# A change to a kernel

A Trainium2 kernel in raw Bass. Each change is traced through the code before it is run; then its result is given, and at the end why.

## The inputs

The reference program's inputs, by name, type and shape:

~~~text
x: float32 [50000, 64]
src: int32 [50000]
dst: int32 [50000]
edge_attr_32: float32 [50000, 32]
edge_weight: float32 [50000]
L1_gnn_eps: float32 [1]
L1_gnn_self_W0: float32 [64, 128]
L1_gnn_self_b0: float32 [128]
L1_gnn_self_g0: float32 [128]
L1_gnn_self_beta0: float32 [128]
L1_gnn_self_W1: float32 [128, 64]
L1_gnn_self_b1: float32 [64]
L1_gnn_self_g1: float32 [64]
L1_gnn_self_beta1: float32 [64]
L1_gnn_msg_W0: float32 [96, 128]
L1_gnn_msg_b0: float32 [128]
L1_gnn_msg_g0: float32 [128]
L1_gnn_msg_beta0: float32 [128]
L1_gnn_msg_W1: float32 [128, 64]
L1_gnn_msg_b1: float32 [64]
L1_gnn_msg_g1: float32 [64]
L1_gnn_msg_beta1: float32 [64]
L1_gnn_node_W0: float32 [64, 128]
L1_gnn_node_b0: float32 [128]
L1_gnn_node_g0: float32 [128]
L1_gnn_node_beta0: float32 [128]
L1_gnn_node_W1: float32 [128, 64]
L1_gnn_node_b1: float32 [64]
L1_gnn_node_g1: float32 [64]
L1_gnn_node_beta1: float32 [64]
~~~

## The kernel

This version passes the check below. Parts that the changes do not touch are left out, as marked.

~~~python
import numpy as np
import concourse.bass as bass
from concourse import mybir
from contextlib import ExitStack
N = 50000
E = 50000
D = 64
DE = 32
H = 128
P = 128
T = 392
NP = P * T
FULL = N // T
REST = N - FULL * T
# ... lines 15 to 23 left out
ALPHA = 0.1
XD = D + 1
BIG = 1 << 22
Q = 4
ROUNDS = T // Q
NROUNDS = ROUNDS // 2
TAILS = REST // (2 * Q)
assert REST % (2 * Q) == 0
LEAD_M, LEAD_N = 8, 9
NS = 2
# ... lines 34 to 39 stand in the diff
def build_program(nc, A, out):
    fp32, i32 = mybir.dt.float32, mybir.dt.int32
    ALU, ACT, AX = mybir.AluOpType, mybir.ActivationFunctionType, mybir.AxisListType
    OFF = bass.IndirectOffsetOnAxis
    ds = bass.ds
    def dram(name, shape, dt=fp32):
        return nc.dram_tensor(name, shape, dt).ap()
    xa = dram("xa", [NP, XD])
# ... lines 48 to 62 left out
    xa_g, x1_g, ea_g = grid(xa), grid(x1), grid(edge_attr)
    run_g = [grid(t[0:NP, :]) for t in run_sums]
    msg_g, agg_g = grid(msg_sums[0:NP, :]), grid(aggr_src[0:NP, :])
    xa_flat = xa.rearrange("n (d o) -> (n d) o", o=1)
    out_g = out[0:FULL * T, :].rearrange("(p t) d -> p t d", t=T)
    ctx = ExitStack()
    with ctx:
        ctx.enter_context(nc.allow_non_contiguous_dma(reason="a column of indices beside the rows, and the partitions' next ids"))
        def sb(name, shape, dt=fp32):
            return ctx.enter_context(nc.sbuf_tensor(name, shape, dt))
        def pb(name, shape, dt=fp32):
            return ctx.enter_context(nc.psum_tensor(name, shape, dt))
# ... lines 75 to 88 left out
        before = sb("before", [P, U])
# ... lines 90 to 103 left out
        ident = sb("ident", [P, P])
# ... lines 105 to 114 left out
        got = [sb(f"got{b}", [P, U, XD]) for b in range(2)]
        idx = [sb(f"idx{b}", [P, U], i32) for b in range(2)]
        idx_out = [sb(f"idx_out{b}", [P, U], i32) for b in range(2)]
        sums = [sb(f"sums{b}", [P, U, D]) for b in range(2)]
        c_mean = sb("c_mean", [P, U])
        c_sq = sb("c_sq", [P, U])
# ... lines 121 to 127 stand in the diff
        b1 = {m: sb(f"b1_{m}", [1, D]) for m in MLPS}
        c0 = {m: sb(f"c0_{m}", [P, D]) for m in MLPS}
        g1 = {m: sb(f"g1_{m}", [P, D]) for m in MLPS}
        beta1 = {m: sb(f"beta1_{m}", [P, D]) for m in MLPS}
        eps1 = sb("eps1", [P, 1])
        arena = xw[:, :, :].rearrange("p t d -> p (t d)")
        used = [0]
        def carve(*shape):
            size = int(np.prod(shape))
            a = arena[:, used[0]:used[0] + size]
            used[0] += size
            if len(shape) == 2:
                a = a.rearrange("p (a b) -> p a b", b=shape[1])
            return a
        xrow = [carve(U, D) for _ in range(2)]
        x_in = [[carve(Q, D + DE), carve(Q, D + DE)] for _ in range(2)]
        xt = [carve(Q * P) for _ in range(NS)]
        ht, sq = ([[carve(Q * P) for _ in range(NS)] for _ in range(2)] for _ in range(2))
        u, usq = ([carve(NS * Q, D) for _ in range(2)] for _ in range(2))
        msq, v1, v1c, sd1, rs1, mn, v2, sd2, rs2 = (carve(NS * Q) for _ in range(9))
# ... lines 148 to 151 left out
        e_agg, e_got, e_x1, e_x, e_y, e_sq, e_out = ([carve(NS * Q, D) for _ in range(2)] for _ in range(7))
# ... lines 153 to 160 left out
        ps_a = ps[0:NS]
        QW = D + 2
        def bank(s, b):
            return ps[NS + NS * b + s]
        def output(s, b):
            return bank(s, b)[:, 0:Q * QW].rearrange("p (q w) -> p q w", w=QW)
        ps_eq, ps_sum = ps[6], ps[7]
        names = """const_pads const_zeros const_all prep ids_ready zrow_ready graph_ready in_loaded weights_loaded
            weights_mm weights_ready row_col_ready xa_ready copied ids_written lp_slots_ready eq_before_ps before_done before_kept
            add_rows_written nodes_loaded node_rows_written scaled0 scaled scanned carry_ps carry_ready carry_added
            c_step c_act t_done xt_ready h_done ht_ready msq_ready v1_ready v1c_ready sq_ready q_done sd_ready rs_ready scaled_u u_ready
            relu_ready mean_sum centred usq_ready var_ready sd2_ready rs2_ready normed gained out_ready
            eq_ps eq_ready dsum_ps dsum_ready adds_done e_ready e_res f_sum f_cen f_sq f_var f_sd
            f_rs f_out src_slot_ready pool_passed pe_passed sp_passed out_freed""".split()
        (const_pads, const_zeros, const_all, prep, ids_ready, zrow_ready, graph_ready, in_loaded, weights_loaded,
         weights_mm, weights_ready, row_col_ready, xa_ready, copied, ids_written, lp_slots_ready, eq_before_ps, before_done, before_kept,
         add_rows_written, nodes_loaded, node_rows_written, scaled0, scaled, scanned, carry_ps, carry_ready,
         carry_added, c_step, c_act, t_done, xt_ready, h_done, ht_ready, msq_ready, v1_ready, v1c_ready, sq_ready, q_done, sd_ready,
         rs_ready, scaled_u, u_ready, relu_ready, mean_sum, centred, usq_ready, var_ready, sd2_ready,
         rs2_ready, normed, gained, out_ready, eq_ps, eq_ready, dsum_ps, dsum_ready, adds_done, e_ready,
# ... lines 181 to 191 stand in the diff
        def per_step(eng, body):
            with eng.Fori(0, (K_STEPS - 2) // 2) as pair:
                body(2 * pair + 1, 0, 1)
                body(2 * pair + 2, 1, 0)
            body(K_STEPS - 1, 0, 1)
        LAST = 1
# ... lines 198 to 206 left out
        def live(x, total):
            return not isinstance(x, int) or 0 <= x < total
        def later(x, by):
            return not isinstance(x, int) or x >= by
        SELF = (0, ("self", "self"), NROUNDS)
        MSG = (NS * NROUNDS, ("msg", "msg"), ROUNDS)
        NODE = (NS * (NROUNDS + ROUNDS), ("node", "node"), NROUNDS)
        def items(net, x):
            before, names, total = net
            if live(x, total):
                for s, m in enumerate(names):
                    yield s, m, before + len(names) * x + s + 1
        def both(net, x):
# ... lines 220 to 227 stand in the diff
            if value is not None:
                eng.wait_ge(signal, value)
        S_TAIL, M_TAIL, N_TAIL = 4, ADD_LAG, 4
        def norm_and_self(eng, body):
            for c in range(SELF_R):
                body(0, c, None, 0)
# ... lines 234 to 241 left out
            for r in range((PAIRS - 1) * SELF_R, NROUNDS + S_TAIL):
                body(None, r - (PAIRS - 1) * SELF_R, r, r % 2)
        def bc(a, n):
            return a.unsqueeze(2).to_broadcast([P, a.shape[1], n])
        def rows(a, q):
            return a.unsqueeze(1).to_broadcast([P, q, a.shape[1]])
        @block.sync
        def _(sp):
            sp.wait_ge(const_pads, 3)
            for t, a in ((src_t, A["src"]), (dst_t, A["dst"]), (weight, A["edge_weight"])):
                sp.dma_start(t[0:FULL, 0:T], a[0:FULL * T].rearrange("(p t) -> p t", t=T)).then_inc(in_loaded, 16)
                sp.dma_start(t[FULL:FULL + 1, 0:REST], a[FULL * T:N].rearrange("(p t) -> p t", p=1)).then_inc(in_loaded, 16)
            sp.dma_start(dst_t[0:FULL - 1, T:T + 1],
                         A["dst"][T:FULL * T].rearrange("(p t) -> p t", t=T)[:, 0:1]).then_inc(in_loaded, 16)
            sp.dma_start(dst_t[FULL - 1:FULL, T:T + 1],
                         A["dst"][FULL * T:FULL * T + 1].rearrange("(p t) -> p t", p=1)).then_inc(in_loaded, 16)
            sp.wait_ge(zrow_ready, 1)
            sp.dma_start(xa_g[:, :, D:XD].bitcast(i32), node_row_t[:, :].unsqueeze(2)).then_inc(row_col_ready, 16)
            sp.wait_ge(const_zeros, 1)
            sp.dma_start(xa[N:N + P, 0:D], zeros[:, 0:D]).then_inc(xa_ready, 16)
# ... lines 262 to 269 stand in the diff
            sp.dma_start(line(src_vals), src_f[:, :]).then_inc(ids_written, 16)
# ... lines 271 to 276 stand in the diff
            sp.dma_start(edge_attr[N + P:NP, :], zeros[0:NP - N - P, 0:DE]).then_inc(copied, 16)
            for b in range(2):
                sp.wait_ge(lp_written[b], 16 * U * PAIRS)
            sp.dma_start(node_row_t[:, :].unsqueeze(2), xa_g[:, :, D:XD].bitcast(i32)).then_inc(nodes_loaded, 16)
            sp.wait_ge(nodes_loaded, 16)
            sp.dma_start(line(node_rows), node_row_t[:, :]).then_inc(node_rows_written, 16)
# ... lines 283 to 293 left out
            def pass0_out(i, b):
                store_sums(0, 0, i, b)
                sp.wait_ge(scaled0, 3 * (2 * i + b) + 1)
                sp.sem_inc(sp_passed, 1)
# ... lines 298 to 329 left out
            def norm_part(i, c):
                if c == 0 and later(i, 1):
                    sp.wait_ge(x1_stored[0], 16 * i)
                    sp.sem_inc(sp_passed, 1)
                if c == 1:
                    if live(i + 1, PAIRS):
# ... lines 336 to 339 left out
                if c == 3 and later(i, 1):
                    sp.wait_ge(x1_stored[1], 16 * i)
                    sp.sem_inc(sp_passed, 1)
                if c == 4:
                    store_x1(i, 0)
                    if live(i + 1, PAIRS):
                        load_x(i + 1, 0)
                        fill_idx(K_STEPS, i + 1, 1, node_rows)
            def self_round(r, b):
                if live(r, NROUNDS):
                    if later(r, 2):
                        sp.wait_ge(t_done, NS * (r - 1))
                    sp.sem_inc(sp_passed, 1)
                    sp.dma_start(e_x[b], x1_g[:, ds(NS * Q * r, NS * Q), :]).then_inc(self_loaded[b], 16)
                y = r - 4
                if live(y, NROUNDS):
                    sp.wait_ge(out_ready, NS * (y + 1))
                    sp.dma_start(agg_g[:, ds(NS * Q * y, NS * Q), :], e_y[b]).then_inc(self_stored[b], 16)
            def msg_round(r, b):
                if live(r, ROUNDS):
# ... lines 360 to 363 left out
                    if later(r, 2):
                        sp.wait_ge(t_done, MSG[0] + NS * (r - 1))
                    for t in range(2):
                        sp.dma_start(x_in[b][t][:, :, D:D + DE], ea_g[:, ds(r * Q, Q), :]).then_inc(m_rows[b], 16)
                y = r - 3
                if live(y, ROUNDS):
# ... lines 370 to 374 left out
                if live(y, ROUNDS):
                    if later(y, 2):
                        sp.wait_ge(adds_done, 16 * Q * (y - 1))
                        sp.sem_inc(sp_passed, 1)
                    sp.dma_start(m_add[o][:, :], line(add_rows)[:, ds(y * Q, Q)]).then_inc(m_add_loaded[o], 16)
                y = r - 5
                if live(y, ROUNDS):
# ... lines 382 to 386 left out
            def norm_self_round(i, c, r, b):
                if i is not None:
# ... lines 389 to 398 left out
                if r is not None:
# ... lines 400 to 405 left out
            def node_round(r, b):
                if live(r, NROUNDS):
                    if later(r, 2):
                        sp.wait_ge(e_ready, r - 1)
# ... lines 410 to 413 left out
                if live(y, NROUNDS):
# ... lines 415 to 418 left out
                if live(y, NROUNDS):
# ... lines 420 to 422 left out
            def node_tail(y, b):
                sp.dma_start(out[ds(FULL * T + NS * Q * y, NS * Q), :].rearrange("(o q) d -> o q d", o=1),
                             e_out[b][FULL:FULL + 1]).then_inc(tail_stored[b], 16)
            def free_out(y, b, tails):
                if live(y, NROUNDS):
                    sp.wait_ge(out_stored[b], 16 * (y - b + 2))
                    sp.sem_inc(sp_passed, 1)
                    if tails:
                        sp.wait_ge(tail_stored[b], 8 * (y - b + 2))
                    sp.sem_inc(out_freed, 1)
            def with_tail(r, b):
                node_round(r, b)
                if live(r - 6, TAILS):
                    node_tail(r - 6, b)
                free_out(r - 7, 1 - b, live(r - 7, TAILS))
# ... lines 438 to 450 left out
            for b in range(2):
                sp.wait_ge(tail_stored[b], 16 * ((TAILS + 1 - b) // 2))
            with sp.Fori(0, (NROUNDS - first) // 2) as k:
                for b in range(2):
                    without_tail(2 * k + first + b, (first + b) % 2)
            for r in range(first + (NROUNDS - first) // 2 * 2, NROUNDS + 6):
                without_tail(r, r % 2)
            for b in range(2):
                sp.wait_ge(out_stored[b], 16 * 2 * ((NROUNDS + 1 - b) // 2))
        @block.gpsimd
        def _(pool):
# ... lines 462 to 469 left out
            nc.gpsimd.memset(ident[:, :], 0.0).then_inc(const_all, 1)
            nc.gpsimd.memset(ones[:, :], 1.0).then_inc(const_all, 1)
            nc.gpsimd.memset(mean_h[:, :], 1.0 / H).then_inc(const_all, 1)
# ... lines 473 to 476 left out
            nc.gpsimd.affine_select(out=ident[:, :], in_=ident[:, :], compare_op=ALU.not_equal, fill=1.0,
# ... lines 478 to 482 left out
            def passed():
                pool.sem_inc(pool_passed, 1)
# ... lines 485 to 500 left out
            def end_of_pass(s, table):
# ... lines 502 to 506 left out
                pool.indirect_dma_start(table, OFF(ap=fix_row[:, 0:1], axis=0), carry[:, :], None,
                                        compute_op=ALU.add).then_inc(carry_added, 16)
                pool.wait_ge(carry_added, 16 * (s + 1))
                passed()
            def one_pass(table, width, s):
                for b in range(2):
                    gather_group(table, width, s, 0, b)
                with pool.Fori(1, PAIRS) as i:
# ... lines 515 to 521 stand in the diff
            pool.wait_ge(copied, 16 * (4 + 3))
            end_of_pass(0, run_sums[0][:, :])
            def one_step(s, source, target):
                one_pass(run_sums[source][:, :], D, s)
                end_of_pass(s, run_sums[target][:, :])
            per_step(pool, one_step)
# ... lines 528 to 536 left out
            def msg_round(r, b):
                y = r - ADD_LAG
                o = (b - ADD_LAG) % 2
                if live(r, ROUNDS):
                    pool.wait_ge(m_idx[b], 16 * (r - b + 2))
                    if later(r, 2):
                        pool.wait_ge(t_done, MSG[0] + NS * (r - 1))
                    passed()
                for t in range(Q):
                    if live(r, ROUNDS):
                        pool.indirect_dma_start(x_in[b][0][:, t, 0:D], None, x1[:, :],
                                                OFF(ap=m_src[b][:, t:t + 1], axis=0)).then_inc(m_got[b], 16)
                        pool.indirect_dma_start(x_in[b][1][:, t, 0:D], None, x1[:, :],
                                                OFF(ap=m_dst[b][:, t:t + 1], axis=0)).then_inc(m_got[b], 16)
                    if live(y, ROUNDS):
                        pool.wait_ge(dsum_ready, y + 1)
                        pool.wait_ge(m_add_loaded[o], 8 * (y - o + 2))
                        if isinstance(y, int) and y == 0 and t == 0:
                            for h in range(2):
                                pool.wait_ge(self_stored[h], 16 * ((NROUNDS + 1 - h) // 2))
# ... lines 557 to 559 left out
                        pool.indirect_dma_start(aggr_src[:, :], OFF(ap=m_add[o][:, t:t + 1], axis=0),
                                                dsum[o][:, t, :], None, compute_op=ALU.add).then_inc(adds_done, 16)
# ... lines 562 to 565 left out
            pool.indirect_dma_start(msg_sums[:, :], OFF(ap=fix_row[:, 0:1], axis=0), carry[:, :], None,
                                    compute_op=ALU.add).then_inc(carry_added, 16)
            pool.wait_ge(carry_added, 16 * (K_STEPS + 1))
            def node_gathers(r, b):
                pool.wait_ge(e_idx_loaded[b], 8 * (r - b + 2))
                if later(r, 2):
                    pool.wait_ge(e_ready, r - 1)
                passed()
                for t in range(NS * Q):
                    pool.indirect_dma_start(e_got[b][:, t, :], None, msg_sums[:, :],
                                            OFF(ap=e_idx[b][:, t:t + 1], axis=0)).then_inc(e_gathered[b], 16)
            rounds(pool, NROUNDS, LEAD_N, 0, node_gathers)
        @block.scalar
# ... lines 579 to 585 stand in the diff
                act.dma_start(b1[m][:, :], w["b1"].unsqueeze(0)).then_inc(weights_loaded, 16)
                act.dma_start(g1[m][:, :], w["g1"].partition_broadcast(P)).then_inc(weights_loaded, 16)
                act.dma_start(beta1[m][:, :], w["beta1"].partition_broadcast(P)).then_inc(weights_loaded, 16)
            act.dma_start(eps1[:, :], A["L1_gnn_eps"].partition_broadcast(P)).then_inc(weights_loaded, 16)
            act.wait_ge(const_all, 12)
            act.wait_ge(weights_ready, 1)
            def scaled_x(i, b):
                act.wait_ge(x_loaded[b], 16 * (i + 1))
                nc.scalar.activation(xrow[b], xrow[b], ACT.Copy, scale=1.0 + ALPHA).then_inc(c_act, 1)
            def norm_squares(i, b):
                act.wait_ge(c_step, C_OPS * (2 * i + b) + 4)
                nc.scalar.activation(xrow[b], sums[b][:, :, :], ACT.Square).then_inc(c_act, 1)
# ... lines 598 to 600 left out
            def norm_part(i, c):
                if i is None:
# ... lines 603 to 606 left out
                    norm_squares(i, 0)
                if c == 3:
                    norm_dev(i, 0)
                    scaled_x(i, 1)
                if c == 5:
                    norm_squares(i, 1)
# ... lines 613 to 622 stand in the diff
                    wait_old(act, q_done, since(net, x, n, 2))
                    nc.scalar.activation(ht[b][s], bank(s, b)[:, :], ACT.Relu, bias=cols[m][:, 0:1]).then_inc(ht_ready, 1)
            def squares(net, x, b):
                for s, m, n in items(net, x):
                    act.wait_ge(ht_ready, n)
                    nc.scalar.activation(sq[b][s], ht[b][s], ACT.Square).then_inc(sq_ready, 1)
            def mean_squares(net, x, b):
# ... lines 630 to 636 stand in the diff
                    wait_old(act, rs_ready, since(net, x, n, 1))
                    nc.scalar.activation(sd1, v1c, ACT.Sqrt, bias=eps_mlp[:, 0:1]).then_inc(sd_ready, NS)
            def relu(net, x, b):
                for m, n in both(net, x):
                    act.wait_ge(u_ready, n)
                    nc.scalar.activation(u[b], u[b], ACT.Relu).then_inc(relu_ready, NS)
            def u_squares(net, x, b):
                for m, n in both(net, x):
                    act.wait_ge(centred, n)
                    wait_old(act, var_ready, since(net, x, n, 2))
                    nc.scalar.activation(usq[b], u[b], ACT.Square).then_inc(usq_ready, NS)
            def u_dev(net, x):
                for m, n in both(net, x):
                    act.wait_ge(var_ready, n)
                    wait_old(act, rs2_ready, since(net, x, n, 1))
                    nc.scalar.activation(sd2, v2, ACT.Sqrt, bias=eps_mlp[:, 0:1], scale=1.0 / D).then_inc(sd2_ready, NS)
            def msg_sum(y, b):
                if live(y, ROUNDS):
# ... lines 655 to 657 left out
                    nc.scalar.activation(dsum[b], ps_sum[:, 0:Q * D].rearrange("p (q d) -> p q d", d=D), ACT.Copy).then_inc(dsum_ready, 1)
            def norm_self_round(i, c, r, b):
                if r is not None:
                    mean_squares(SELF, r - 2, b)
                    transposed_rows(SELF, r)
                    u_dev(SELF, r - 3)
                    hidden_dev(SELF, r - 2)
                    relu(SELF, r - 2, b)
                norm_part(i, c)
                if r is not None:
                    hidden(SELF, r, b)
                    squares(SELF, r, b)
                    u_squares(SELF, r - 2, b)
            norm_and_self(act, norm_self_round)
            def msg_round(r, b):
                mean_squares(MSG, r - 2, b)
                transposed_rows(MSG, r)
                u_dev(MSG, r - 3)
                hidden_dev(MSG, r - 2)
                relu(MSG, r - 2, b)
                msg_sum(r - 4, b)
                hidden(MSG, r, b)
                squares(MSG, r, b)
                u_squares(MSG, r - 2, b)
            rounds(act, ROUNDS, LEAD_M, M_TAIL, msg_round)
            def final_squares(y, b):
                if live(y, NROUNDS):
# ... lines 685 to 687 left out
                    nc.scalar.activation(e_sq[b], e_y[b], ACT.Square).then_inc(f_sq, 1)
            def final_dev(y):
                if live(y, NROUNDS):
# ... lines 691 to 694 left out
            def node_round(r, b):
                mean_squares(NODE, r - 2, b)
                transposed_rows(NODE, r)
                u_dev(NODE, r - 3)
                hidden_dev(NODE, r - 2)
                relu(NODE, r - 2, b)
                final_dev(r - 4)
                hidden(NODE, r, b)
                squares(NODE, r, b)
                u_squares(NODE, r - 2, b)
                final_squares(r - 3, 1 - b)
            rounds(act, NROUNDS, LEAD_N, N_TAIL, node_round)
        @block.vector
        def _(dve):
            V = nc.vector
            chain = [0]
            def link(ins):
                chain[0] += 1
                ins.then_inc(prep, 1)
# ... lines 714 to 718 left out
            V.tensor_scalar(head_len[:, :], dst_f[:, 0:1], 0.0, None, ALU.mult).then_inc(ids_ready, 1)
            link(V.tensor_scalar(weight9[:, :], weight[:, :], 1.0 - ALPHA, None, ALU.mult))
# ... lines 721 to 723 left out
            link(V.tensor_scalar(before_all[:, :], dst_f[:, 0:T], float(XD), float(D), ALU.mult, ALU.add))
            link(V.scalar_tensor_tensor(lp_index[:, :], scratch[:, :], float(BIG), before_all[:, :], ALU.mult, ALU.add))
            dve.wait_ge(ids_ready, 1)
            link(V.tensor_tensor(scratch[:, :], dst_f[:, 0:T], dst_f[:, 0:1].to_broadcast([P, T]), ALU.is_equal))
            link(V.tensor_reduce(head_len[:, :], scratch[:, :], AX.X, ALU.add))
            link(V.tensor_tensor(fix_row[:, :], head_len[:, :], row0[:, :], ALU.add))
            link(V.tensor_copy(trash_f[:, :], trash_t[:, :]))
            link(V.tensor_scalar(center[:, :], ident[:, :], -1.0 / H, None, ALU.add))
            dve.wait_ge(weights_mm, 1)
            link(V.scalar_tensor_tensor(carry_sel[:, :], ps[0][:, 0:P], dst_f[:, T - 1:T], upper[:, :], ALU.is_equal, ALU.mult))
            V.tensor_copy(gate_v[:, 0:1], carry_sel[:, 0:1]).then_inc(graph_ready, 1)
            def lp_slots(i, b):
                g = 2 * i + b
                V.tensor_scalar(lp_slot[b][:, :], lp_index[:, ds(g * U, U)], 0.0, None, ALU.add).then_inc(lp_slots_ready, 1)
# ... lines 738 to 744 stand in the diff
            link(V.tensor_scalar(g1["self"][:, :], g1["self"][:, :], eps1[:, 0:1], None, ALU.mult))
            link(V.tensor_scalar(beta1["self"][:, :], beta1["self"][:, :], eps1[:, 0:1], None, ALU.mult))
            dve.wait_ge(weights_mm, 3)
            for k, m in enumerate(MLPS):
                link(V.tensor_copy(c0[m][:, :], ps[1][:, k * D:(k + 1) * D]))
                link(V.tensor_copy(wc[m][:, 0:D], ps[2][:, k * D:(k + 1) * D]))
                link(V.tensor_copy(wc[m][:, D:D + 1], mean_h[:, :]))
            V.tensor_copy(gate_v[:, 1:2], wc["node"][:, 0:1]).then_inc(weights_ready, 1)
            def count_before(i, b):
                g = 2 * i + b
                V.tensor_scalar(src_slot[b][:, :], src_f[:, ds(g * U, U)], 0.0, None, ALU.add).then_inc(src_slot_ready, 1)
# ... lines 756 to 758 left out
                for c in range(U // Q):
                    bank = ps[6 + (b + c) % 2]
                    dve.wait_ge(eq_before_ps, U // Q * g + c + 1)
                    for t in range(Q):
                        k = c * Q + t
                        ins = V.scalar_tensor_tensor(bank[:, t * P:(t + 1) * P], bank[:, t * P:(t + 1) * P],
                                                     src_slot[b][:, k:k + 1], lower[:, :], ALU.is_equal, ALU.mult,
                                                     accum_out=before[:, k:k + 1])
                    ins.then_inc(before_done, 1)
# ... lines 768 to 778 left out
            link(V.tensor_tensor(scratch[:, :], scratch[:, :], before_all[:, :], ALU.mult))
            V.tensor_tensor(add_row_t[:, :], src_f[:, :], scratch[:, :], ALU.subtract).then_inc(before_kept, 1)
            def scan_chunk(s, i, b, c):
# ... lines 782 to 784 left out
                for t in range(c * CH, c * CH + CH):
# ... lines 786 to 789 left out
                    V.scalar_tensor_tensor(sums[b][:, t, :], prev, same[:, ds(g * U + t, 1)], got[b][:, t, 0:D],
                                           ALU.mult, ALU.add).then_inc(scanned, 1)
            def pass0_group(i, b):
# ... lines 793 to 798 left out
                V.tensor_tensor(got[b][:, :, 0:D], got[b][:, :, 0:D], bc(weight[:, ds(g * U, U)], D), ALU.mult).then_inc(scaled0, 1)
                dve.wait_ge(scaled0, 3 * g + 2)
                V.tensor_scalar(xw[:, ds(g * U, U), :], got[b][:, :, 0:D], ALPHA, None, ALU.mult).then_inc(scaled0, 1)
# ... lines 802 to 815 left out
            def one_step(s, source, target):
                with dve.Fori(0, PAIRS) as i:
                    for b in range(2):
                        g = 2 * i + b
                        for c in range(CHUNKS):
# ... lines 821 to 824 left out
                            V.tensor_tensor(rows_c, rows_c, bc(weight9[:, at], D), ALU.mult).then_inc(scaled, 1)
                            dve.wait_ge(scaled, done + 1)
                            V.tensor_tensor(rows_c, rows_c, xw[:, at, :], ALU.add).then_inc(scaled, 1)
# ... lines 828 to 831 left out
            def norm_step(i, b, k):
# ... lines 833 to 836 left out
                else:
# ... lines 838 to 844 left out
                    ins = V.scalar_tensor_tensor(sums[b][:, :, :], got[b][:, :, 0:D], 1.0 - ALPHA, xrow[b], ALU.mult, ALU.add)
                if k == 1:
                    ins = V.tensor_reduce(c_mean[:, :], sums[b][:, :, :], AX.X, ALU.add)
                if k == 2:
                    ins = V.tensor_scalar(c_mean[:, :], c_mean[:, :], 1.0 / D, None, ALU.mult)
                if k == 3:
                    ins = V.tensor_tensor(sums[b][:, :, :], sums[b][:, :, :], bc(c_mean[:, :], D), ALU.subtract)
                if k == 4:
                    dve.wait_ge(c_act, 3 * g + 2)
                    ins = V.tensor_reduce(c_sq[:, :], xrow[b], AX.X, ALU.add)
                if k == 5:
                    dve.wait_ge(c_act, 3 * g + 3)
                    ins = V.reciprocal(c_rs[:, :], c_sd[:, :])
                if k == 6:
                    ins = V.tensor_tensor(sums[b][:, :, :], sums[b][:, :, :], bc(c_rs[:, :], D), ALU.mult)
                ins.then_inc(c_step, 1)
            NORM_PARTS = (((0, 0), (0, 1)), ((0, 2), (0, 3)), ((0, 4),), ((0, 5), (0, 6), (1, 0)),
                          ((1, 1), (1, 2), (1, 3)), ((1, 4),), ((1, 5), (1, 6)))
# ... lines 863 to 869 stand in the diff
                    wait_old(dve, sd_ready, since(net, x, n, 1))
                    V.tensor_scalar(v1c, v1, 0.0, None, ALU.max).then_inc(v1c_ready, NS)
            def hidden_rs(net, x):
                for m, n in both(net, x):
                    dve.wait_ge(sd_ready, n)
                    V.reciprocal(rs1, sd1).then_inc(rs_ready, NS)
            def scale_hidden(net, x, b):
# ... lines 877 to 883 stand in the diff
                    V.tensor_tensor(u[b], u[b], rows(c0[m][:, :], NS * Q), ALU.add).then_inc(u_ready, NS)
            def u_sums(net, x, b):
                for m, n in both(net, x):
                    dve.wait_ge(relu_ready, n)
                    V.tensor_reduce(mn, u[b], AX.X, ALU.add).then_inc(mean_sum, NS)
            def u_centre(net, x, b):
                for m, n in both(net, x):
                    dve.wait_ge(mean_sum, n)
                    V.scalar_tensor_tensor(u[b], bc(mn, D), -1.0 / D, u[b], ALU.mult, ALU.add).then_inc(centred, NS)
            def u_vars(net, x, b):
                for m, n in both(net, x):
                    dve.wait_ge(usq_ready, n)
                    wait_old(dve, sd2_ready, since(net, x, n, 1))
                    V.tensor_reduce(v2, usq[b], AX.X, ALU.add).then_inc(var_ready, NS)
            def u_rs(net, x):
                for m, n in both(net, x):
                    dve.wait_ge(sd2_ready, n)
                    V.reciprocal(rs2, sd2).then_inc(rs2_ready, NS)
            def norm(net, x, b, outs, free):
                for m, n in both(net, x):
                    dve.wait_ge(rs2_ready, n)
                    free()
                    V.tensor_tensor(outs, u[b], bc(rs2, D), ALU.mult).then_inc(normed, NS)
            def gain(net, x, outs):
                for m, n in both(net, x):
                    dve.wait_ge(normed, n)
                    V.tensor_tensor(outs, outs, rows(g1[m][:, :], NS * Q), ALU.mult).then_inc(gained, NS)
            def bias(net, x, outs):
                for m, n in both(net, x):
                    dve.wait_ge(gained, n)
                    V.tensor_tensor(outs, outs, rows(beta1[m][:, :], NS * Q), ALU.add).then_inc(out_ready, NS)
# ... lines 915 to 919 left out
            def norm_self_round(i, c, r, b):
                if r is not None:
                    hidden_var(SELF, r - 2, b)
                    u_vars(SELF, r - 3, 1 - b)
                    hidden_var_0(SELF, r - 2)
                    u_rs(SELF, r - 3)
                    hidden_rs(SELF, r - 2)
                    norm(SELF, r - 3, 1 - b, e_y[1 - b], self_free(r - 3, 1 - b))
                    scale_hidden(SELF, r - 2, b)
                    gain(SELF, r - 3, e_y[1 - b])
                    add_c0(SELF, r - 2, b)
                    bias(SELF, r - 3, e_y[1 - b])
                    u_sums(SELF, r - 2, b)
                    u_centre(SELF, r - 2, b)
                if i is not None:
# ... lines 935 to 939 left out
            def msg_scan(y, b, t):
                if live(y, ROUNDS):
                    if t == 0:
                        if later(y, 2):
                            dve.wait_ge(msum_stored[b], 8 * (y - b))
                        dve.wait_ge(out_ready, MSG[0] + NS * (y + 1))
                    dve.wait_ge(scanned, T * K_STEPS + Q * y + t)
                    prev = msum[b][:, t - 1, :] if t else msum[1 - b][:, Q - 1, :]
                    V.scalar_tensor_tensor(msum[b][:, t, :], prev, same[:, ds(y * Q + t, 1)], messages[b][:, t, :],
                                           ALU.mult, ALU.add).then_inc(scanned, 1)
            def equal_src(y, b):
                if live(y, ROUNDS):
# ... lines 952 to 955 left out
                    V.tensor_tensor(eq[b], ps_eq[:, :].rearrange("p (q n) -> p q n", n=P), bc(m_val[b][:, :], P),
                                    ALU.is_equal).then_inc(eq_ready, 1)
            def msg_round(r, b):
# ... lines 959 to 964 left out
                hidden_var(MSG, r - 2, b)
                u_vars(MSG, y, o)
                hidden_var_0(MSG, r - 2)
                equal_src(y, o)
                u_rs(MSG, y)
                hidden_rs(MSG, r - 2)
                norm(MSG, y, o, outs, free)
                scale_hidden(MSG, r - 2, b)
                gain(MSG, y, outs)
                add_c0(MSG, r - 2, b)
                bias(MSG, y, outs)
                u_sums(MSG, r - 2, b)
                msg_scan(y, o, 0)
                u_centre(MSG, r - 2, b)
# ... lines 979 to 982 left out
            def node_inputs(r, b):
                if live(r, NROUNDS):
                    dve.wait_ge(e_loaded[b], 8 * (r - b + 2))
                    dve.wait_ge(e_gathered[b], 16 * Q * (r - b + 2))
                    if later(r, 2):
                        dve.wait_ge(t_done, NODE[0] + NS * (r - 1))
                    V.tensor_tensor(e_x[b], e_agg[b], e_got[b], ALU.add).then_inc(e_ready, 1)
            def residual(y, b):
                if live(y, NROUNDS):
                    dve.wait_ge(out_ready, NODE[0] + NS * (y + 1))
                    dve.wait_ge(e_x1_loaded[b], 8 * (y - b + 2))
                    V.tensor_tensor(e_y[b], e_y[b], e_x1[b], ALU.add).then_inc(e_res, 1)
            def final_sums(y, b):
                if live(y, NROUNDS):
                    dve.wait_ge(e_res, y + 1)
                    V.tensor_reduce(f_mn, e_y[b], AX.X, ALU.add).then_inc(f_sum, 1)
            def final_centre(y, b):
                if live(y, NROUNDS):
                    dve.wait_ge(f_sum, y + 1)
                    V.scalar_tensor_tensor(e_y[b], bc(f_mn, D), -1.0 / D, e_y[b], ALU.mult, ALU.add).then_inc(f_cen, 1)
            def final_vars(y, b):
                if live(y, NROUNDS):
# ... lines 1005 to 1007 left out
                    V.tensor_reduce(f_v2, e_sq[b], AX.X, ALU.add).then_inc(f_var, 1)
            def final_rs(y):
                if live(y, NROUNDS):
                    dve.wait_ge(f_sd, y + 1)
                    V.reciprocal(f_rs_t, f_sd_t).then_inc(f_rs, 1)
            def final_norm(y, b):
                if live(y, NROUNDS):
# ... lines 1015 to 1017 left out
                    V.tensor_tensor(e_out[b], e_y[b], bc(f_rs_t, D), ALU.mult).then_inc(f_out, 1)
            def node_round(r, b):
                o = 1 - b
                node_inputs(r, b)
                hidden_var(NODE, r - 2, b)
                u_vars(NODE, r - 3, o)
                hidden_var_0(NODE, r - 2)
                final_vars(r - 4, b)
                u_rs(NODE, r - 3)
                hidden_rs(NODE, r - 2)
                norm(NODE, r - 3, o, e_y[o], lambda: None)
                scale_hidden(NODE, r - 2, b)
                gain(NODE, r - 3, e_y[o])
                add_c0(NODE, r - 2, b)
                bias(NODE, r - 3, e_y[o])
                final_rs(r - 4)
                residual(r - 3, o)
                u_sums(NODE, r - 2, b)
                final_sums(r - 3, o)
                u_centre(NODE, r - 2, b)
                final_centre(r - 3, o)
                final_norm(r - 4, b)
            rounds(dve, NROUNDS, LEAD_N, N_TAIL, node_round)
        @block.tensor
        def _(pe):
            M = nc.tensor.matmul
# ... lines 1044 to 1050 stand in the diff
                ins = M(at, ones[0:1, :], b1[m][:, :], start=False, stop=True)
            ins.then_inc(weights_mm, 1)
            pe.wait_ge(prep, WG_STEPS)
            for k, m in enumerate(MLPS):
                ins = M(ps[2][:, k * D:(k + 1) * D], center[:, :], wc[m][:, 0:D], start=True, stop=True)
            ins.then_inc(weights_mm, 1)
            def src_rows(i, b):
                g = 2 * i + b
                pe.wait_ge(src_slot_ready, g + 1)
                for c in range(U // Q):
                    bank = ps[6 + (b + c) % 2]
                    if not (isinstance(i, int) and b == 0 and c < 2):
                        pe.wait_ge(before_done, U // Q * g + c - 1)
                    for t in range(Q):
                        k = c * Q + t
                        ins = nc.tensor.transpose(bank[:, t * P:(t + 1) * P], src_slot[b][:, k:k + 1].to_broadcast([P, P]), ident[:, :])
                    ins.then_inc(eq_before_ps, 1)
# ... lines 1068 to 1072 left out
            def carries(s, tail):
                if tail is None:
# ... lines 1075 to 1078 left out
                if not (isinstance(s, int) and s == 0):
                    pe.wait_ge(carry_ready, s)
                M(ps[0][:, 0:D], carry_sel[:, :], tail, start=True, stop=True).then_inc(carry_ps, 1)
            pe.wait_ge(graph_ready, 1)
            carries(0, None)
            per_step(pe, lambda s, source, target: carries(s, None))
# ... lines 1085 to 1103 stand in the diff
                    for t in range(Q):
                        M(output(s, b)[:, t, 0:D + 1], ht[b][s][:, t * P:(t + 1) * P], wc[m][:, :], start=True, stop=True)
            def hidden_squares(net, x, b):
                for s, m, n in items(net, x):
                    pe.wait_ge(sq_ready, n)
                    for t in range(Q):
                        ins = M(output(s, b)[:, t, D + 1:D + 2], sq[b][s][:, t * P:(t + 1) * P], mean_h[:, :], start=True, stop=True)
                    ins.then_inc(q_done, 1)
            def src_columns(y, b):
                if live(y, ROUNDS):
# ... lines 1114 to 1116 left out
                    for t in range(Q):
                        ins = nc.tensor.transpose(ps_eq[:, t * P:(t + 1) * P], m_val[b][:, t:t + 1].to_broadcast([P, P]), ident[:, :])
                    ins.then_inc(eq_ps, 1)
            def column_sums(y, b):
                if live(y, ROUNDS):
                    pe.wait_ge(out_ready, MSG[0] + NS * y + 2)
                    pe.wait_ge(eq_ready, y + 1)
                    if later(y, 1):
                        pe.wait_ge(dsum_ready, y)
                    for t in range(Q):
                        ins = M(ps_sum[:, t * D:(t + 1) * D], eq[b][:, t, :], messages[b][:, Q + t, :], start=True, stop=True)
# ... lines 1128 to 1134 stand in the diff
            norm_and_self(pe, norm_self_round)
            def msg_round(r, b):
# ... lines 1137 to 1143 stand in the diff
                column_sums(r - 4, b)
                hidden_squares(MSG, r - 1, 1 - b)
            rounds(pe, ROUNDS, LEAD_M, M_TAIL, msg_round)
# ... lines 1147 to 1153 stand in the diff
            rounds(pe, NROUNDS, LEAD_N, N_TAIL, node_round)
def kernel(**inputs):
    from concourse import bacc
    from concourse.bass_utils import run_bass_kernel_spmd
    nc = bacc.Bacc("TRN2", target_bir_lowering=False, num_devices=1)
    arrays, aps = {}, {}
    for name, value in inputs.items():
        a = np.ascontiguousarray(value)
        arrays[f"in_{name}"] = a
        aps[name] = nc.dram_tensor(f"in_{name}", a.shape, mybir.dt.from_np(a.dtype), kind="ExternalInput").ap()
    out = nc.dram_tensor("out_x", (N, D), mybir.dt.float32, kind="ExternalOutput").ap()
# ... lines 1165 to 1167 left out
~~~

## The check

Each version is built for the chip and then run in the instruction-level simulator with its race detector on. The run must end, and the outputs must be finite and agree with the reference within bounds. A version can fail by a data race, a semaphore race, a deadlock, NaN or inf, wrong values, a read of memory that it has not written, or a refusal by the build. The simulator fills memory that was never written with NaN and refuses most reads of bytes that still belong to an earlier tile.

## Change 1, to the kernel above

~~~diff
--- before.py
+++ after.py
@@ -34,6 +34,7 @@
 ADD_LAG = 6
 SELF_R = 2 * U // (NS * Q)
 assert PAIRS % 2 == 1 and SELF_R == 7 and U == 28
+X_PARTS = 20
 EPS_MLP = 1e-6
 EPS_OUT = 1e-5
 MLPS = ("msg", "self", "node")
@@ -121,7 +122,7 @@
         c_sd = sb("c_sd", [P, U])
         c_rs = sb("c_rs", [P, U])
         KIN = {"msg": D + DE, "self": D, "node": D}
-        w0 = {m: sb(f"w0_{m}", [KIN[m], H]) for m in MLPS}
+        w0 = {m: sb(f"w0_{m}", [KIN[m] if m == "msg" else NS * D, H]) for m in MLPS}
         w1 = {m: sb(f"w1_{m}", [H, D]) for m in MLPS}
         wc = {m: sb(f"wc_{m}", [H, D + 1]) for m in MLPS}
         cols = {m: sb(f"cols_{m}", [H, 3]) for m in MLPS}
@@ -181,11 +182,11 @@
          e_res, f_sum, f_cen, f_sq, f_var, f_sd, f_rs, f_out, src_slot_ready, pool_passed, pe_passed, sp_passed, out_freed) = [sem(n) for n in names]
         (lp_written, idx_loaded, idx_saved, x_loaded, x1_stored, m_idx, m_rows, m_val_loaded, m_got,
          m_add_loaded, msum_stored, self_stored, e_idx_loaded, e_loaded, e_x1_loaded, e_gathered, out_stored,
-         tail_stored, self_loaded) = [
+         tail_stored, self_loaded, x_copied) = [
             [sem(f"{n}{b}") for b in range(2)] for n in
             ("lp_written idx_loaded idx_saved x_loaded x1_stored m_idx m_rows m_val_loaded m_got "
              "m_add_loaded msum_stored self_stored e_idx_loaded e_loaded e_x1_loaded e_gathered out_stored "
-             "tail_stored self_loaded").split()]
+             "tail_stored self_loaded x_copied").split()]
         gathered = [[sem(f"gathered{b}{c}") for c in range(CHUNKS)] for b in range(2)]
         sums_stored = [[sem(f"sums_stored{b}{c}") for c in range(CHUNKS)] for b in range(2)]
         block = ctx.enter_context(nc.Block())
@@ -220,8 +221,12 @@
             before, names, total = net
             if live(x, total):
                 yield names[0], before + NS * (x + 1)
-        def half(a, s):
-            return a[:, s * Q:(s + 1) * Q]
+        def half(net, a, s):
+            if net is MSG:
+                return a[:, s * Q:(s + 1) * Q]
+            if len(a.shape) == 2:
+                return a.rearrange("p (q s) -> p s q", s=NS)[:, s]
+            return a.rearrange("p (q s) d -> p s q d", s=NS)[:, s]
         def since(net, x, n, d):
             return n - d * NS if later(x, d) else net[0] or None
         def wait_old(eng, signal, value):
@@ -262,8 +267,6 @@
             sp.dma_start(xa[N + P:NP, 0:D], zeros[0:NP - N - P, 0:D]).then_inc(xa_ready, 16)
             for t in (*run_sums, msg_sums, aggr_src):
                 sp.dma_start(t[NP:NP + P, :], zeros[:, 0:D]).then_inc(copied, 16)
-            sp.wait_ge(weights_loaded, 16 * 25)
-            sp.dma_start(xa[0:N, 0:D], A["x"][:, :]).then_inc(xa_ready, 16)
             sp.wait_ge(ids_ready, 1)
             sp.dma_start(line(src_ids), src_t[:, :]).then_inc(ids_written, 16)
             sp.dma_start(line(dst_ids), dst_t[:, 0:T]).then_inc(ids_written, 16)
@@ -271,6 +274,13 @@
             sp.wait_ge(ids_written, 48)
             for b in range(2):
                 sp.dma_start(idx[b][:, :], line(src_ids)[:, b * U:(b + 1) * U]).then_inc(idx_loaded[b], 16)
+            sp.wait_ge(weights_loaded, 16 * 27)
+            step = N // X_PARTS
+            for k in range(X_PARTS):
+                if k >= 2:
+                    sp.wait_ge(x_copied[k % 2], 16 * (k // 2))
+                    sp.sem_inc(sp_passed, 1)
+                sp.dma_start(xa[k * step:(k + 1) * step, 0:D], A["x"][k * step:(k + 1) * step, :]).then_inc(x_copied[k % 2], 16)
             sp.dma_start(edge_attr[0:E, :].rearrange("(a b) d -> a (b d)", b=25),
                          A["edge_attr_32"].rearrange("(a b) d -> a (b d)", b=25)).then_inc(copied, 16)
             sp.dma_start(edge_attr[N:N + P, :], zeros[:, 0:DE]).then_inc(copied, 16)
@@ -515,7 +525,9 @@
                     for b in range(2):
                         pool.wait_ge(scanned, T * s + U * (2 * i + b - 1))
                         gather_group(table, width, s, i, b)
-            pool.wait_ge(xa_ready, 16 * 3)
+            pool.wait_ge(xa_ready, 16 * 2)
+            for b in range(2):
+                pool.wait_ge(x_copied[b], 16 * X_PARTS // 2)
             passed()
             one_pass(xa[:, :], XD, 0)
             pool.wait_ge(graph_ready, 1)
@@ -579,7 +591,9 @@
         def _(act):
             for m in MLPS:
                 w = {k: A[f"L1_gnn_{m}_{k}"] for k in ("W0", "b0", "g0", "beta0", "W1", "b1", "g1", "beta1")}
-                act.dma_start(w0[m][:, :], w["W0"]).then_inc(weights_loaded, 16)
+                act.dma_start(w0[m][0:KIN[m], :], w["W0"]).then_inc(weights_loaded, 16)
+                if m != "msg":
+                    act.dma_start(w0[m][D:2 * D, :], w["W0"]).then_inc(weights_loaded, 16)
                 act.dma_start(w1[m][:, :], w["W1"]).then_inc(weights_loaded, 16)
                 for c, k in enumerate(("b0", "g0", "beta0")):
                     act.dma_start(cols[m][:, c:c + 1], w[k].rearrange("(p o) -> p o", o=1)).then_inc(weights_loaded, 16)
@@ -613,10 +627,16 @@
                 if c == 6:
                     norm_dev(i, 1)
             def transposed_rows(net, x):
-                for s, m, n in items(net, x):
-                    act.wait_ge(t_done, n)
-                    wait_old(act, h_done, since(net, x, n, 1))
-                    nc.scalar.activation(xt[s][0:KIN[m], :], ps_a[s][0:KIN[m], :], ACT.Copy).then_inc(xt_ready, 1)
+                if net is MSG:
+                    for s, m, n in items(net, x):
+                        act.wait_ge(t_done, n)
+                        wait_old(act, h_done, since(net, x, n, 1))
+                        nc.scalar.activation(xt[s][0:KIN[m], :], ps_a[s][0:KIN[m], :], ACT.Copy).then_inc(xt_ready, 1)
+                else:
+                    for m, n in both(net, x):
+                        act.wait_ge(t_done, n)
+                        wait_old(act, h_done, since(net, x, n, 1))
+                        nc.scalar.activation(xt[0], ps_a[0][:, :], ACT.Copy).then_inc(xt_ready, NS)
             def hidden(net, x, b):
                 for s, m, n in items(net, x):
                     act.wait_ge(h_done, n)
@@ -630,7 +650,7 @@
                 for s, m, n in items(net, x):
                     act.wait_ge(q_done, n)
                     wait_old(act, v1_ready, since(net, x, n, 1))
-                    nc.scalar.activation(half(msq, s), output(s, b)[:, :, D], ACT.Square).then_inc(msq_ready, 1)
+                    nc.scalar.activation(half(net, msq, s), output(s, b)[:, :, D], ACT.Square).then_inc(msq_ready, 1)
             def hidden_dev(net, x):
                 for m, n in both(net, x):
                     act.wait_ge(v1c_ready, n)
@@ -738,7 +758,7 @@
                 V.tensor_scalar(row_slot[b][:, :], row_id[:, ds(g * U, U)], 0.0, None, ALU.add).then_inc(lp_slots_ready, 1)
             for b in range(2):
                 lp_slots(0, b)
-            dve.wait_ge(weights_loaded, 16 * 25)
+            dve.wait_ge(weights_loaded, 16 * 27)
             for k, m in enumerate(MLPS):
                 link(V.tensor_scalar(wc[m][:, 0:D], w1[m][:, :], cols[m][:, 1:2], None, ALU.mult))
             link(V.tensor_scalar(eps1[:, :], eps1[:, :], 1.0, None, ALU.add))
@@ -863,7 +883,7 @@
             def hidden_var(net, x, b):
                 for s, m, n in items(net, x):
                     dve.wait_ge(msq_ready, n)
-                    V.scalar_tensor_tensor(half(v1, s), half(msq, s), -1.0, output(s, b)[:, :, D + 1], ALU.mult, ALU.add).then_inc(v1_ready, 1)
+                    V.scalar_tensor_tensor(half(net, v1, s), half(net, msq, s), -1.0, output(s, b)[:, :, D + 1], ALU.mult, ALU.add).then_inc(v1_ready, 1)
             def hidden_var_0(net, x):
                 for m, n in both(net, x):
                     dve.wait_ge(v1_ready, n)
@@ -877,7 +897,7 @@
                 for s, m, n in items(net, x):
                     dve.wait_ge(rs_ready, n)
                     wait_old(dve, normed, since(net, x, n, 2))
-                    V.tensor_tensor(half(u[b], s), output(s, b)[:, :, 0:D], bc(half(rs1, s), D), ALU.mult).then_inc(scaled_u, 1)
+                    V.tensor_tensor(half(net, u[b], s), output(s, b)[:, :, 0:D], bc(half(net, rs1, s), D), ALU.mult).then_inc(scaled_u, 1)
             def add_c0(net, x, b):
                 for m, n in both(net, x):
                     dve.wait_ge(scaled_u, n)
@@ -1044,7 +1064,7 @@
             pe.wait_ge(const_all, 12)
             pe.wait_ge(ids_ready, 1)
             M(ps[0][:, 0:P], dst_f[:, 0:1].to_broadcast([P, P]), ident[:, :], start=True, stop=True).then_inc(weights_mm, 1)
-            pe.wait_ge(weights_loaded, 16 * 25)
+            pe.wait_ge(weights_loaded, 16 * 27)
             for k, m in enumerate(MLPS):
                 at = ps[1][:, k * D:(k + 1) * D]
                 M(at, cols[m][:, 2:3].to_broadcast([P, P]), w1[m][:, :], start=True, stop=False)
@@ -1085,19 +1105,30 @@
             pe.wait_ge(weights_ready, 1)
             pe.wait_ge(carry_ready, K_STEPS)
             pe.wait_ge(before_done, U // Q * GROUPS)
-            def transposes(net, x, xs, ready):
-                for s, m, n in items(net, x):
+            def transposes(x, xs, ready):
+                for s, m, n in items(MSG, x):
                     ready(s)
-                    wait_old(pe, xt_ready, since(net, x, n, 1))
+                    wait_old(pe, xt_ready, since(MSG, x, n, 1))
                     pe.sem_inc(pe_passed, 1)
                     for t in range(Q):
                         ins = nc.tensor.transpose(ps_a[s][0:KIN[m], t * P:(t + 1) * P], xs[s][:, t, :], ident[:, :])
                     ins.then_inc(t_done, 1)
+            def pair_transposes(net, x, xs):
+                for m, n in both(net, x):
+                    wait_old(pe, xt_ready, since(net, x, n, 1))
+                    for t in range(Q):
+                        ins = nc.tensor.transpose(ps_a[0][:, t * P:(t + 1) * P],
+                                                  xs[:, NS * t:NS * (t + 1), :].rearrange("p s d -> p (s d)"), ident[:, :])
+                    ins.then_inc(t_done, NS)
             def hidden(net, x, b):
                 for s, m, n in items(net, x):
                     pe.wait_ge(xt_ready, n)
                     wait_old(pe, scaled_u, since(net, x, n, 2))
-                    M(bank(s, b)[:, :], w0[m][:, :], xt[s][0:KIN[m], :], start=True, stop=True).then_inc(h_done, 1)
+                    if net is MSG:
+                        weights, rows_t = w0[m][:, :], xt[s][0:KIN[m], :]
+                    else:
+                        weights, rows_t = w0[m][s * D:(s + 1) * D, :], xt[0][s * D:(s + 1) * D, :]
+                    M(bank(s, b)[:, :], weights, rows_t, start=True, stop=True).then_inc(h_done, 1)
             def second_layer(net, x, b):
                 for s, m, n in items(net, x):
                     pe.wait_ge(ht_ready, n)
@@ -1128,7 +1159,9 @@
                     ins.then_inc(dsum_ps, 1)
             def norm_self_round(i, c, r, b):
                 if r is not None:
-                    transposes(SELF, r, [half(e_x[b], s) for s in range(NS)], lambda s: pe.wait_ge(self_loaded[b], 8 * (r - b + 2)))
+                    if live(r, NROUNDS):
+                        pe.wait_ge(self_loaded[b], 8 * (r - b + 2))
+                    pair_transposes(SELF, r, e_x[b])
                     second_layer(SELF, r - 1, 1 - b)
                     hidden(SELF, r, b)
                     hidden_squares(SELF, r - 1, 1 - b)
@@ -1137,7 +1170,7 @@
                 def ready(s):
                     pe.wait_ge(m_got[b], 16 * Q * (r - b + 2))
                     pe.wait_ge(m_rows[b], 16 * (r - b + 2))
-                transposes(MSG, r, x_in[b], ready)
+                transposes(r, x_in[b], ready)
                 src_columns(r - 3, 1 - b)
                 second_layer(MSG, r - 1, 1 - b)
                 hidden(MSG, r, b)
@@ -1147,7 +1180,9 @@
             carries(K_STEPS, msum[1][:, Q - 1, :])
             pe.wait_ge(carry_ready, K_STEPS + 1)
             def node_round(r, b):
-                transposes(NODE, r, [half(e_x[b], s) for s in range(NS)], lambda s: pe.wait_ge(e_ready, r + 1))
+                if live(r, NROUNDS):
+                    pe.wait_ge(e_ready, r + 1)
+                pair_transposes(NODE, r, e_x[b])
                 second_layer(NODE, r - 1, 1 - b)
                 hidden(NODE, r, b)
                 hidden_squares(NODE, r - 1, 1 - b)
~~~

### Trace

1. Hunks in order.
- `X_PARTS = 20` is new.
- `w0` for self and node becomes `[NS * D, H]` = [128, 128].
- A semaphore pair `x_copied` is added, in both the tuple and the name string.
- `half` takes `net` and interleaves outside MSG.
- SP loses the single copy of x into `xa`; 20 copies of x come later, behind `weights_loaded` 27.
- Pool waits `xa_ready` 32 and both `x_copied` instead of `xa_ready` 48.
- ACT loads `w0` twice for self and node.
- `transposed_rows` makes one copy of `ps_a[0]` into `xt[0]` for SELF and NODE.
- `msq`, `v1`, `u` and `rs1` go through the new `half`.
- DVE and PE wait `weights_loaded` 27.
- PE gets `pair_transposes` and a `hidden` that reads half of `xt[0]`.
- The self and node rounds call them.

2. Count of `weights_loaded`. Per net: `w0`, `w1`, three `cols`, `b1`, `g1`, `beta1` = 8, times 3 is 24, plus `eps1` is 25. Two extra `w0[m][D:2*D, :]` loads give 27. All printed waits say `16 * 27`, which is the full total, so no partial count is relied on.

3. Does `w0` grow? The tensor was [64, 128] fp32, 512 bytes per partition, and partitions do not change the reservation. No growth. For self, rows 0:64 come from `w0[m][0:KIN[m], :]` and rows 64:128 from the second load; the msg tensor stays [96, 128] and is filled by the first. All bytes read by `hidden` are written before `weights_ready`, which DVE raises after its wait for 27.

4. Copies of x. `step` = 50000 // 20 = 2500, and 20 × 2500 = 50000, so every row is covered. k = 0, 1: no wait. k = 2: waits `x_copied[0]` ≥ 16, with exactly one DMA issued on it. k = 11: waits `x_copied[1]` ≥ 80, with k = 1, 3, 5, 7, 9 issued, five. k = 19: ≥ 144, nine issued. Each wait is the full count of what has been issued on that semaphore, so the Trainium skill's DMA page warning (two DMAs in flight sharing one semaphore) does not apply. Pool waits `16 * X_PARTS // 2` = 160 on each: ten DMAs per parity. Closed.

5. `xa_ready` now gets two increments, from `xa[N:N + P]` and `xa[N + P:NP]`; Pool waits 32. `copied` still gets 4 + 3 DMAs for `16 * (4 + 3)`. The row-id column D of `xa` is disjoint from columns 0:D, so the scatter that `lp_written` counts does not touch the copied bytes.

6. Can SP's new order hang? SP waits `ids_ready`, `ids_written` 48, then `weights_loaded`. The ACT weight DMAs shown have no wait before them. DVE raises `ids_ready` ahead of its own wait for the weights. The loop waits only on SP's own DMAs. Pool's wait on `x_copied` comes at pass 0, and SP's later `lp_written` wait comes after the copies, so no cycle is found in the printed lines.

7. Semaphore names. The tuple ends `self_loaded, x_copied` and the string ends `self_loaded x_copied`; the positions agree. The names list holds 72, twenty pairs make 40, and the chunk lists add 4 × CHUNKS. CHUNKS is not printed; at 28 the total would be 224, against the 256 on the core, of which some are reserved.

8. Layout of the pair transpose. `xs[:, NS * t:NS * (t + 1), :].rearrange("p s d -> p (s d)")` is [128, 128] contiguous, rows 2t and 2t+1. After the transpose, partitions 0:64 of block t hold row 2t and 64:128 hold row 2t+1. Four blocks of 128 columns fill bank `ps[0]` completely, so `nc.scalar.activation(xt[0], ps_a[0][:, :], ACT.Copy)` reads only written bytes; both sides are [128, 512].

9. Does the output order match? `hidden` for s uses `xt[0][s*D:(s+1)*D, :]`, so column block t of `ht[b][s]` is row 2t+s. `output(s, b)[:, t]` is then row 2t+s. `half` on `u` is `"p (q s) d -> p s q d"` then `[:, s]`, element q = index 2q+s. `msq`, `v1` and `rs1` use `"p (q s) -> p s q"`, the same index. So `u` is in the natural order of `e_x`, which is what `agg_g`, `e_x1` and `e_out` expect. `bc(half(net, rs1, s), D)` is [128, 4] broadcast to [128, 4, 64], matching the PSUM operand.

10. Operand legality of the s = 1 matmul. Stationary `w0[m][64:128, :]` and moving `xt[0][64:128, :]` both start at partition 64 with K = 64. The TensorE page states that the row tile follows the operands' start partition at 0/32/64/96. Both fit.

11. Row tiles and PSUM. The PSUM page says that different row tiles may not write one bank at the same time. s = 0 writes `bank(0, b)` = ps[2 + 2b] and s = 1 writes `bank(1, b)` = ps[3 + 2b]: for b = 0 banks 2 and 3, for b = 1 banks 4 and 5. Never the same bank for two concurrent row tiles. The next write into bank 2 is `second_layer`, behind `ht_ready`, which follows `h_done`. No collision.

12. Semaphore counts. SELF x = 0: `both` gives n = 2; pair transposes raise `t_done` by NS to 2; ACT waits 2 and raises `xt_ready` to 2; `hidden` waits 1 and then 2, both met by that single increment. x = 1: PE waits `xt_ready` ≥ 2 before overwriting `ps[0]`; ACT waits `h_done` ≥ 2 before overwriting `xt[0]`, so both halves have been read. Last x = 48: n = 98, PE waits 96. Each holds.

13. `e_x` reuse. SP loads round r after `t_done` ≥ 2(r−1), which pair r−2 brings. DVE waits `NODE[0] + NS * (r - 1)` likewise. `self_loaded[b]` ≥ 8(r−b+2): r = 0 gives 16, r = 1 with b = 1 gives 16, r = 2 gives 32. Correct.

14. Change of layout between nets. MSG x = 0 writes `msq` columns 0:4 where SELF used even columns. `wait_old` uses `since`, which returns `net[0]` = 98 for x = 0, thus all SELF reads of `msq` are over. `u`: `normed` ≥ 98 at x = 0 and 1. `xt`: `h_done` ≥ 98. For NODE, `net[0]` covers all MSG items. Closed by `return n - d * NS if later(x, d) else net[0] or None`.

15. Interleaved halves in flight together. ACT may write odd columns of `msq` while DVE reads the even ones. The bytes are disjoint, so no access overlaps. VectorE's new operands all start at partition 0, with one PSUM input each.

16. `pair_transposes` has no `pe_passed` increment. No printed line waits on `pe_passed`. Two waits precede the first transpose, as many as `hidden` issues before its matmul. The lines of `norm_and_self` left out cannot be checked.

17. Weighing. No fault was found. The riskiest new access is the single `xt[0]` shared by both items; `wait_old(act, h_done, since(net, x, n, 1))` with n from `both` closes it. The row-64 matmuls come next, closed by separate banks. The forecast is a pass.

Verdict before the run: it passes the check (chance of passing: 88 in 100).

### Result

The version passed the check.

## Why change 1 passed

A near version failed with a semaphore race:

~~~text
SemaphoreRace: SP (I-81) waits for semaphore $112 xa_ready >= 48, which can be met by SP (I-78) (incremented it to 48) and also by SP (I-79) (incremented it to 64): on hardware the wait may pass after either.
~~~

From that version to this one:

~~~diff
--- before.py
+++ after.py
@@ -183,9 +183,9 @@
         (lp_written, idx_loaded, idx_saved, x_loaded, x1_stored, m_idx, m_rows, m_val_loaded, m_got,
          m_add_loaded, msum_stored, self_stored, e_idx_loaded, e_loaded, e_x1_loaded, e_gathered, out_stored,
-         tail_stored, self_loaded) = [
+         tail_stored, self_loaded, x_copied) = [
             [sem(f"{n}{b}") for b in range(2)] for n in
             ("lp_written idx_loaded idx_saved x_loaded x1_stored m_idx m_rows m_val_loaded m_got "
              "m_add_loaded msum_stored self_stored e_idx_loaded e_loaded e_x1_loaded e_gathered out_stored "
-             "tail_stored self_loaded").split()]
+             "tail_stored self_loaded x_copied").split()]
         gathered = [[sem(f"gathered{b}{c}") for c in range(CHUNKS)] for b in range(2)]
         sums_stored = [[sem(f"sums_stored{b}{c}") for c in range(CHUNKS)] for b in range(2)]
@@ -279,7 +279,7 @@
             for k in range(X_PARTS):
                 if k >= 2:
-                    sp.wait_ge(xa_ready, 16 * (2 + k - 1))
+                    sp.wait_ge(x_copied[k % 2], 16 * (k // 2))
                     sp.sem_inc(sp_passed, 1)
-                sp.dma_start(xa[k * step:(k + 1) * step, 0:D], A["x"][k * step:(k + 1) * step, :]).then_inc(xa_ready, 16)
+                sp.dma_start(xa[k * step:(k + 1) * step, 0:D], A["x"][k * step:(k + 1) * step, :]).then_inc(x_copied[k % 2], 16)
             sp.dma_start(edge_attr[0:E, :].rearrange("(a b) d -> a (b d)", b=25),
                          A["edge_attr_32"].rearrange("(a b) d -> a (b d)", b=25)).then_inc(copied, 16)
@@ -526,5 +526,7 @@
                         pool.wait_ge(scanned, T * s + U * (2 * i + b - 1))
                         gather_group(table, width, s, i, b)
-            pool.wait_ge(xa_ready, 16 * (2 + X_PARTS))
+            pool.wait_ge(xa_ready, 16 * 2)
+            for b in range(2):
+                pool.wait_ge(x_copied[b], 16 * X_PARTS // 2)
             passed()
             one_pass(xa[:, :], XD, 0)
~~~

The place most easily broken is the throttled copy of x into `xa`: from the third copy on, SP waits for an older one while a newer one is still in flight. The near version counted everything on `xa_ready`. At k = 2 its wait `16 * (2 + k - 1)` asks for 48. The message says that I-78, reaching 48, and I-79, reaching 64, can both meet it; these are likely the copies k = 0 and k = 1, both in flight.

This version gives each parity its own semaphore and waits `sp.wait_ge(x_copied[k % 2], 16 * (k // 2))`. At k = 2 that is 16 with one copy issued on `x_copied[0]`; at k = 19 it is 144 with nine issued on `x_copied[1]`. Every wait is the full count issued so far, so no later copy can meet it. Pool then waits 32 on `xa_ready` (two zero-fills) and 160 on each `x_copied` (ten copies), again full counts.

The rule comes from the message, and the DMA page of the Trainium skill agrees: DMAs in flight sharing a semaphore can fill each other's count. The near version's Pool wait, `16 * (2 + X_PARTS)`, was still a full count, so by the code its early throttle would not by itself have let Pool read rows too soon; not run on a chip.

The trace in hindsight. The forecast was right. Step 4 decided it: it ran k = 2, 11 and 19 by hand and found each wait equal to everything issued on that semaphore, and 160 for Pool; the recount agrees. Step 5's 32 on `xa_ready` completes it. Step 17 named the shared `xt[0]` as the riskiest access, while the near run points at step 4's waits. Step 5's scatter counted by `lp_written` rests on left-out lines, as does step 9 on how `e_x1` is loaded. Step 7's 28 for CHUNKS is an assumed bound. The pass settles, for the simulator only, the pair transposes, the matmuls from partition 64 and the missing `pe_passed` increment.

To carry over. When one DMA is split into several with a limited number in flight, check that each wait equals the full count issued so far on its semaphore, or that each increment it leaves out is ordered after those it counts; a wait for an older copy needs a semaphore that a newer copy does not increment, unless that increment is ordered after the wait or after the older copy's increment.
